# A change to a kernel

A Trainium2 kernel in Tile for eight cores. Each change is traced through the code before it is run; then its result is given, and at the end why.

## The inputs

From the reference program:

~~~python
kernel_name = 'mk_xattn_ffn_d1_seqx_r4_b990bf'
~~~

The reference program's inputs, by name, type and shape, before any split over the cores:

~~~text
x: bfloat16 [4, 512, 512]
ctx_2048: bfloat16 [4, 1024, 512]
L0_xattn_Wq: bfloat16 [512, 512]
L0_xattn_Wg: bfloat16 [512, 512]
L0_xattn_bg: bfloat16 [512]
L0_xattn_Wkv: bfloat16 [1024, 512]
L0_xattn_Wo: bfloat16 [512, 512]
L0_ffn_Wr: bfloat16 [512, 8]
L0_ffn_We: bfloat16 [8, 512, 512]
L0_ffn_be: bfloat16 [8, 512]
~~~

## The kernel

This version passes the check below.

~~~python
import contextlib
from concourse import bass, mybir
from concourse.libnrt import (
    PhysicalAddress,
    get_dma_mask_from_physical,
    logical_to_physical_core_id,
)
BF = mybir.dt.bfloat16
F32 = mybir.dt.float32
AF = mybir.ActivationFunctionType
ALU = mybir.AluOpType
WARM = 16
WARM2 = 6
EPS2_HI = 134.0 * 2.0**-26
def input_shard_spec():
    return {
        "x": (("core_a", "core_b"), "hbm", None),
        "ctx_2048": (("core_a", "core_b"), "hbm", None),
    }
def kernel(tc, ins, outs):
    ET = mybir.EngineType
    with tc.manual_schedule(engines={ET.PE, ET.Activation, ET.DVE, ET.SP, ET.Pool}):
        _body(tc, ins, outs)
def _body(tc, ins, outs):
    nc = tc.nc
    out = outs[0]
    x, ctx = ins["x"], ins["ctx_2048"]
    Wq, Wg, bg = ins["L0_xattn_Wq"], ins["L0_xattn_Wg"], ins["L0_xattn_bg"]
    Wkv, Wo = ins["L0_xattn_Wkv"], ins["L0_xattn_Wo"]
    Wr, We, be = ins["L0_ffn_Wr"], ins["L0_ffn_We"], ins["L0_ffn_be"]
    groups = [list(range(8))]
    with (
        tc.sbuf_pool(name="const", bufs=1) as cp,
        tc.sbuf_pool(name="work", bufs=2) as wp,
        tc.psum_pool(name="ps", bufs=4) as pp,
        contextlib.ExitStack() as es,
    ):
        def mm_tile(shape, name):
            return pp.tile(shape, F32, tag="mm", bufs=4, name=name)
        def tp_tile(shape, name, dt=BF):
            return pp.tile(shape, dt, tag="tp", bufs=2, name=name)
        wkT = cp.tile([128, 4, 512], BF, name="wkT")
        wvT = cp.tile([128, 4, 512], BF, name="wvT")
        wqT = cp.tile([128, 4, 512], BF, name="wqT")
        wgT = cp.tile([128, 4, 512], BF, name="wgT")
        xT = cp.tile([128, 4, 256], BF, name="xT")
        woT = cp.tile([128, 4, 512], BF, name="woT")
        ctxT = cp.tile([128, 4, 512], BF, name="ctxT")
        ctx_sb = cp.tile([128, 4, 512], BF, name="ctx_sb")
        x_sb = cp.tile([128, 2, 512], BF, name="x_sb")
        wo_sb = cp.tile([128, 4, 512], BF, name="wo_sb")
        we_sb = [cp.tile([128, 4, 512], BF, name=f"we_sb{e}") for e in range(8)]
        wr_sb = cp.tile([128, 4, 8], BF, name="wr_sb")
        be_sb = cp.tile([16, 512], BF, name="be_sb")
        bg4 = cp.tile([4, 128], BF, name="bg4")
        def rows(ap):
            return ap.rearrange("(j p) d -> p j d", p=128)
        def load_T(dst, src, r0, r1, d0=0):
            nc.sync.dma_start(out=dst[:, :, d0 : d0 + r1 - r0], in_=src[r0:r1, :], transpose=True)
        ctx_r = rows(ctx[0])
        nc.sync.dma_start(out=ctx_sb[:, 0, :], in_=ctx_r[:, 0, :])
        nc.scalar.dma_start(out=ctx_sb[:, 1, :], in_=ctx_r[:, 1, :])
        load_T(wkT, Wkv, 0, 256)
        load_T(wkT, Wkv, 256, 512, 256)
        load_T(wvT, Wkv, 512, 1024)
        load_T(xT, x[0], 0, 256)
        load_T(wqT, Wq, 0, 512)
        load_T(wgT, Wg, 0, 512)
        load_T(woT, Wo, 0, 512)
        nc.sync.dma_start(out=wo_sb[:], in_=rows(Wo))
        def load_expert(e, after=None):
            ld = nc.sync.dma_start(out=we_sb[e][:], in_=rows(We[e]))
            if after is not None:
                tc.add_manual_dep(
                    ld.ins, after.ins.name,
                    mybir.DependencyInfo(mybir.DependencyClass.Sync, mybir.DependencyReason.DATA),
                    reason="the exchange goes first on the DMA engines")
        ident = cp.tile([128, 128], BF, name="ident")
        ones = cp.tile([128, 128], BF, name="ones")
        mhalf = cp.tile([128, 1], F32, name="mhalf")
        nc.vector.memset(ones[:], 1.0)
        nc.vector.memset(mhalf[:], -0.5)
        nc.gpsimd.affine_select(
            out=ident[:], in_=ones[:], compare_op=ALU.is_equal, fill=0.0, base=0,
            pattern=[[-1, 128]], channel_multiplier=1,
        )
        nc.gpsimd.dma_start(out=ctx_sb[:, 2:4, :], in_=ctx_r[:, 2:4, :])
        bd = cp.tile([128, 4, 128], BF, name="bd")
        ksc = cp.tile([128, 64], BF, name="ksc")
        nc.vector.memset(ksc[:], 0.0)
        nc.vector.memset(bd[:], 0.0)
        eps_p = cp.tile([2, 32], BF, name="eps_p")
        nc.vector.memset(eps_p[:], 2e-6 - EPS2_HI)
        nc.vector.memset(eps_p[0:1, :], EPS2_HI)
        va = [cp.tile([128, 16, 33], BF, name=f"va{s}") for s in range(4)]
        for s in range(4):
            nc.gpsimd.memset(va[s][:, :, 32:33], 1.0)
        nmean_w = cp.tile([128, 128], BF, name="nmean_w")
        nc.vector.memset(nmean_w[:], -1.0 / 512.0)
        mean_w = cp.tile([128, 1], BF, name="mean_w")
        nc.vector.memset(mean_w[:], 1.0 / 512.0)
        wrx = cp.tile([128, 4, 18], BF, name="wrx")
        nc.vector.memset(wrx[:, :, 8:9], 1.0 / 512.0)
        nc.vector.memset(wrx[:, :, 17:18], 0.0)
        nc.gpsimd.memset(be_sb[:], 0.0)
        nc.sync.dma_start(out=be_sb[0:8, :], in_=be[:, :])
        nc.gpsimd.dma_start(out=x_sb[:, 0, :], in_=rows(x[0])[:, 0, :])
        hsel = cp.tile([16, 16, 32], BF, name="hsel")
        nc.gpsimd.tensor_copy(out=hsel[:], in_=ident[0:16, 0:16].unsqueeze(2).to_broadcast([16, 16, 32]))
        sel = cp.tile([16, 8, 128], BF, name="sel")
        nc.gpsimd.tensor_copy(out=sel[:], in_=ident[0:16, 8:16].unsqueeze(2).to_broadcast([16, 8, 128]))
        nc.gpsimd.dma_start(out=x_sb[:, 1, :], in_=rows(x[0])[:, 1, :])
        warm = mm_tile([128, 128], "warm")
        for _ in range(WARM):
            nc.tensor.matmul(warm[:], lhsT=ones[:], rhs=ones[:], start=True, stop=True)
        dve_pid = nc.vector.partition_id()
        def evac(eng, dst, src):
            if eng == "v":
                nc.vector.tensor_copy(out=dst, in_=src)
            else:
                nc.scalar.copy(out=dst, in_=src)
        def transpose_rows(src, dst, eng):
            ps = tp_tile([128, 4, 128], "tp_ps")
            for dt in range(4):
                nc.tensor.transpose(ps[:, dt, :], src[:, dt * 128 : dt * 128 + 128], ident[:])
            evac(eng, dst, ps[:])
        chunks = [(0, 0, 256), (0, 256, 256), (1, 0, 256), (1, 256, 128), (1, 384, 64), (1, 448, 64)]
        mark = cp.tile([128, 1], F32, name="mark")
        kva = cp.tile([128, 8, 132], BF, name="kva")
        allr = [cp.tile([128, 7, n], BF, name=f"allr{c}") for c, (t, f0, n) in enumerate(chunks)]
        kvpool = tc.psum_pool(name="kvpool", bufs=1)
        kp_ = kvpool.__enter__()
        kvps = kp_.tile([128, 4, 33], F32, name="kvps")
        def k_mm(s, kp=None, f0=0, n=512):
            kp = kp or mm_tile([128, 512], "kp")
            for dt in range(4):
                nc.tensor.matmul(
                    kp[:, f0 : f0 + n], lhsT=ctxT[:, dt, s * 128 : s * 128 + 128], rhs=wkT[:, dt, f0 : f0 + n],
                    start=dt == 0, stop=dt == 3)
            return kp
        def k_exp(kp):
            ek = wp.tile([128, 512], BF, name="ek")
            nc.scalar.activation(ek[:], kp[:], AF.Exp)
            return ek
        def k_ev(kp):
            return k_phi(kp, k_exp(kp))
        def k_phi(kp, ek):
            rk = wp.tile([128, 512], BF, name="rk")
            nc.vector.tensor_scalar(out=rk[:], in0=ek[:], scalar1=1.0, scalar2=None, op0=ALU.min)
            kf = wp.tile([128, 512], BF, name="kf", bufs=4)
            nc.vector.scalar_tensor_tensor(out=kf[:], in0=kp[:], scalar=0.0, in1=rk[:], op0=ALU.max, op1=ALU.add)
            return kf
        def v_tile(s):
            vp = mm_tile([128, 16, 32], "vp")
            for dt in range(4):
                nc.tensor.matmul(vp[:], lhsT=ctxT[:, dt, s * 128 : s * 128 + 128], rhs=wvT[:, dt, :], start=dt == 0, stop=dt == 3)
            nc.scalar.copy(out=va[s][:, :, 0:32], in_=vp[:])
        def kv_acc(s, kf):
            for g in range(4):
                for j in range(4):
                    h = 4 * g + j
                    nc.tensor.matmul(
                        kvps[32 * j : 32 * j + 32, g, :], lhsT=kf[:, h * 32 : h * 32 + 32], rhs=va[s][:, h, :],
                        start=(s == 0 and g == 0), stop=(s == 3), skip_group_check=True,
                    )
        mv = cp.tile([128, 2, 2], F32, name="mv")
        mr3 = cp.tile([128, 2, 3], BF, name="mr3")
        xcT = cp.tile([128, 4, 256], BF, name="xcT")
        xnT = cp.tile([128, 4, 256], BF, name="xnT")
        sums = cp.tile([128, 2], F32, name="sums")
        nmean = cp.tile([128, 1], F32, name="nmean")
        def mean_parts(t):
            nc.gpsimd.tensor_copy(out=mr3[:, t, 0:1], in_=mv[:, t, 0:1])
            nc.gpsimd.tensor_tensor(out=mr3[:, t, 1:2], in0=mv[:, t, 0:1], in1=mr3[:, t, 0:1], op=ALU.subtract)
        def rstd(t):
            with nc.allow_low_precision("rstd is a matmul operand"):
                nc.gpsimd.tensor_tensor(out=mr3[:, t, 2:3], in0=mv[:, t, 1:2], in1=mhalf[:], op=ALU.pow)
        def stats_dve(t):
            st = wp.tile([128, 6], F32, name="bn_st")
            nc.vector.bn_stats(out=st[:], in_=x_sb[:, t, :])
            nc.vector.bn_aggr(out=mv[:, t, :], in_=st[:])
            mean_parts(t)
            nc.gpsimd.tensor_scalar_add(mv[:, t, 1:2], mv[:, t, 1:2], 1e-5)
            rstd(t)
        def sum_act(t):
            junk = wp.tile([128, 512], BF, name="junk")
            nc.scalar.activation(junk[:], x_sb[:, t, :], AF.Identity, accum_out=sums[:, 0:1])
            nc.gpsimd.tensor_scalar(out=nmean[:], in0=sums[:, 0:1], scalar1=-1.0 / 512.0, scalar2=None, op0=ALU.mult)
            nc.gpsimd.tensor_scalar(out=mv[:, t, 0:1], in0=sums[:, 0:1], scalar1=1.0 / 512.0, scalar2=None, op0=ALU.mult)
            mean_parts(t)
        def var_act(t):
            junk = wp.tile([128, 512], BF, name="junk")
            nc.scalar.activation(junk[:], x_sb[:, t, :], AF.Square, bias=nmean[:], scale=1.0, accum_out=sums[:, 1:2])
            nc.gpsimd.tensor_scalar(
                out=mv[:, t, 1:2], in0=sums[:, 1:2], scalar1=1.0 / 512.0, scalar2=1e-5, op0=ALU.mult, op1=ALU.add)
            rstd(t)
        def spread_stats(t):
            sp = tp_tile([128, 2, 128], "sp", F32)
            for i in range(2):
                nc.tensor.matmul(sp[:, 0, :], lhsT=mr3[:, t, i : i + 1].to_broadcast([128, 128]), rhs=ident[:], start=i == 0, stop=i == 1)
            nc.tensor.matmul(sp[:, 1, :], lhsT=mr3[:, t, 2:3].to_broadcast([128, 128]), rhs=ident[:], start=True, stop=True)
            rb = wp.tile([128, 128], BF, name="rb")
            nc.scalar.copy(out=rb[:], in_=sp[:, 1, :])
            return sp, rb
        def normalize(t, sp_rb):
            sp, rb = sp_rb
            ts = slice(t * 128, t * 128 + 128)
            nc.vector.tensor_tensor(
                out=xcT[:, :, ts], in0=xT[:, :, ts], in1=sp[:, 0, :].unsqueeze(1).to_broadcast([128, 4, 128]), op=ALU.subtract)
            nc.vector.tensor_tensor(
                out=xnT[:, :, ts], in0=xcT[:, :, ts], in1=rb[:].unsqueeze(1).to_broadcast([128, 4, 128]), op=ALU.mult)
        transpose_rows(ctx_sb[:, 0, :], ctxT[:, :, 0:128], "v")
        transpose_rows(ctx_sb[:, 1, :], ctxT[:, :, 128:256], "a")
        kp0 = k_mm(0, None, 0, 256)
        transpose_rows(ctx_sb[:, 2, :], ctxT[:, :, 256:384], "v")
        kp1 = k_mm(1, None, 0, 256)
        transpose_rows(ctx_sb[:, 3, :], ctxT[:, :, 384:512], "a")
        stats_dve(0)
        kp2 = k_mm(2, None, 0, 256)
        k_mm(0, kp0, 256, 256)
        ek0 = k_exp(kp0)
        kf0 = k_phi(kp0, ek0)
        k_mm(1, kp1, 256, 256)
        ek1 = k_exp(kp1)
        kf1 = k_phi(kp1, ek1)
        sum_act(1)
        k_mm(2, kp2, 256, 256)
        ek2 = k_exp(kp2)
        kf2 = k_phi(kp2, ek2)
        var_act(1)
        nc.gpsimd.dma_start(out=bg4[:], in_=bg.rearrange("(g p) -> g p", p=128))
        nc.gpsimd.dma_start(out=wr_sb[:], in_=rows(Wr))
        kp3 = k_mm(3)
        ek3 = k_exp(kp3)
        n0 = spread_stats(0)
        normalize(0, n0)
        v_tile(0)
        kf3 = k_phi(kp3, ek3)
        v_tile(1)
        n1 = spread_stats(1)
        normalize(1, n1)
        v_tile(2)
        kv_acc(0, kf0)
        kv_acc(1, kf1)
        v_tile(3)
        kv_acc(2, kf2)
        qf = cp.tile([128, 4, 256], BF, name="qf")
        th = cp.tile([128, 4, 256], BF, name="th")
        def q_mm(g2, ggs, qp=None):
            qp = qp or mm_tile([128, 2, 256], "qp")
            for gg in ggs:
                g = g2 * 2 + gg
                for dt in range(4):
                    nc.tensor.matmul(qp[:, gg, :], lhsT=wqT[:, dt, g * 128 : g * 128 + 128], rhs=xnT[:, dt, :], start=dt == 0, stop=dt == 3)
            return qp
        def q_exp(qp):
            eq = wp.tile([128, 2, 256], BF, name="eq")
            nc.scalar.activation(eq[:], qp[:], AF.Exp)
            return eq
        def q_phi(g2, qp, eq):
            rq = wp.tile([128, 2, 256], BF, name="rq")
            nc.vector.tensor_scalar(out=rq[:], in0=eq[:], scalar1=1.0, scalar2=None, op0=ALU.min)
            nc.vector.scalar_tensor_tensor(out=qf[:, 2 * g2 : 2 * g2 + 2, :], in0=qp[:], scalar=0.0, in1=rq[:], op0=ALU.max, op1=ALU.add)
        def g_mm(g2, ggs, gp=None):
            gp = gp or mm_tile([128, 2, 256], "gp")
            for gg in ggs:
                for dt in range(4):
                    nc.tensor.matmul(
                        gp[:, gg, :], lhsT=wgT[:, dt, (g2 * 2 + gg) * 128 : (g2 * 2 + gg) * 128 + 128], rhs=xnT[:, dt, :],
                        start=dt == 0, stop=dt == 3)
            return gp
        def g_tanh(g, gp):
            nc.scalar.activation(th[:, g, :], gp[:, g % 2, :], AF.Tanh, bias=bgT[:, g : g + 1], scale=0.5)
        woc = cp.tile([128, 4, 512], BF, name="woc")
        def center(g, eng):
            if eng == "a":
                nc.scalar.activation(woc[:, g, :], woT[:, g, :], AF.Identity, bias=ncm[:, g, :], scale=1.0)
            else:
                e = nc.vector if eng == "v" else nc.gpsimd
                e.tensor_scalar(out=woc[:, g, :], in0=woT[:, g, :], scalar1=ws[:, g, 8:9], scalar2=None, op0=ALU.subtract)
        qp0 = q_mm(0, [0, 1])
        eq0 = q_exp(qp0)
        kv_acc(3, kf3)
        kvc = cp.tile([128, 4, 33], BF, name="kvc")
        nc.vector.tensor_copy(out=kvc[:], in_=kvps[:])
        kvpool.__exit__(None, None, None)
        cc = es.enter_context(tc.collective(
            replica_groups=groups, shared_outs=[kva[:]] + [a[:] for a in allr], sems=1 + len(chunks)))
        inc = cc.remote_dma_broadcast_einops(
            kva[:], kvc[:].rearrange("p g e -> p (g e)"), remote_sem=cc.sems[0], repeat="R p f -> S p R f")
        sent = nc.gpsimd.memset(mark[:], 0.0)
        cc.wait_inc(cc.sems[0], inc, acquire=[kva[:]])
        load_expert(0, sent)
        for e in range(1, 8):
            load_expert(e)
        qp1 = q_mm(1, [0, 1])
        eq1 = q_exp(qp1)
        bgT = cp.tile([128, 4], F32, name="bgT")
        bps = tp_tile([128, 4], "bps")
        nc.tensor.transpose(bps[:], bg4[:], ident[0:4, 0:4])
        nc.scalar.mul(bgT[:], bps[:], 0.5)
        cps = tp_tile([128, 8], "cps", F32)
        for dt in range(4):
            nc.tensor.matmul(cps[:], lhsT=nmean_w[:], rhs=wr_sb[:, dt, :], start=dt == 0, stop=dt == 3)
        wrc = wp.tile([128, 4, 8], F32, name="wrc")
        nc.vector.tensor_tensor(
            out=wrc[:], in0=wr_sb[:], in1=cps[:].unsqueeze(1).to_broadcast([128, 4, 8]), op=ALU.add)
        nc.vector.tensor_copy(out=wrx[:, :, 0:8], in_=wrc[:])
        nc.vector.tensor_tensor(out=wrx[:, :, 9:17], in0=wrc[:], in1=wrx[:, :, 0:8], op=ALU.subtract)
        q_phi(0, qp0, eq0)
        wms = tp_tile([128, 4, 18], "wms", F32)
        for g in range(4):
            for o in range(4):
                nc.tensor.matmul(
                    wms[:, g, :], lhsT=wo_sb[:, o, g * 128 : g * 128 + 128], rhs=wrx[:, o, :],
                    start=g == 0 and o == 0, stop=o == 3, skip_group_check=True)
        ws = cp.tile([128, 4, 9], F32, name="ws")
        wow = cp.tile([128, 4, 18], BF, name="wow")
        ncm = cp.tile([128, 4, 1], F32, name="ncm")
        nc.vector.tensor_reduce(
            out=ws[:], in_=wms[:].rearrange("p g (k c) -> p g c k", k=2), axis=mybir.AxisListType.X, op=ALU.add)
        nc.gpsimd.tensor_scalar(out=ncm[:], in0=ws[:, :, 8:9], scalar1=-1.0, scalar2=None, op0=ALU.mult)
        nc.gpsimd.tensor_copy(out=wow[:, :, 0:9], in_=ws[:])
        nc.gpsimd.tensor_tensor(out=wow[:, :, 9:18], in0=ws[:], in1=wow[:, :, 0:9], op=ALU.subtract)
        center(0, "p")
        center(1, "a")
        gp0 = g_mm(0, [0, 1])
        g_tanh(0, gp0)
        g_tanh(1, gp0)
        gp1 = g_mm(1, [0])
        q_phi(1, qp1, eq1)
        center(3, "p")
        kvs = cp.tile([128, 4, 33], BF, name="kvs")
        pair = (dve_pid // 2) * 2
        nc.vector.tensor_tensor(
            out=kvs[:].rearrange("p g e -> p (g e)"), in0=kva[:, bass.ds(pair, 1), :].rearrange("p o f -> p (o f)"),
            in1=kva[:, bass.ds(pair + 1, 1), :].rearrange("p o f -> p (o f)"), op=ALU.add)
        for j in range(4):
            p = slice(32 * j, 32 * j + 32)
            nc.vector.tensor_scalar(
                out=ksc[p, j : j + 61 : 20], in0=kvs[p, :, 32:33].rearrange("p g o -> p (g o)"),
                scalar1=2.0, scalar2=None, op0=ALU.mult)
        for j in range(4):
            p = slice(32 * j, 32 * j + 32)
            evac("v", bd[p, :, 32 * j : 32 * j + 32], kvs[p, :, 0:32])
        oppool = tc.psum_pool(name="oppool", bufs=1)
        op_ = oppool.__enter__()
        ops = [op_.tile([128, 512], F32, name=f"op{t}") for t in range(2)]
        agT = cp.tile([128, 4, 256], BF, name="agT")
        def recip_z():
            dn = tp_tile([128, 2, 16], "dn", F32)
            nc.tensor.matmul(
                dn[:].rearrange("p t h -> p (t h)"), lhsT=ones[0:2, :], rhs=eps_p[:], start=True, stop=False, skip_group_check=True)
            for t in range(2):
                for g in range(4):
                    nc.tensor.matmul(
                        dn[:, t, :], lhsT=qf[:, g, t * 128 : t * 128 + 128], rhs=ksc[:, g * 16 : g * 16 + 16],
                        start=False, stop=g == 3, skip_group_check=True)
            zr = wp.tile([128, 2, 16], BF, name="zr")
            with nc.allow_low_precision("z is a matmul operand"):
                nc.vector.reciprocal(out=zr[:], in_=dn[:])
            return zr
        def transpose_z(zr):
            zps = tp_tile([16, 2, 128], "zps")
            for t in range(2):
                nc.tensor.transpose(zps[:, t, :], zr[:, t, :], ident[:])
            zT = wp.tile([16, 256], BF, name="zT")
            nc.scalar.copy(out=zT[:], in_=zps[:].rearrange("h t s -> h (t s)"))
            return zT
        def att_num(h):
            num = mm_tile([128, 2, 256], "num")
            for gg in range(2):
                nc.tensor.matmul(num[:, gg, :], lhsT=bd[:, 2 * h + gg, :], rhs=qf[:, 2 * h + gg, :], start=True, stop=True)
            return num
        def att_gate(h, num):
            tg = wp.tile([128, 2, 256], F32, name="tg")
            nc.vector.scalar_tensor_tensor(
                out=tg[:], in0=th[:, 2 * h : 2 * h + 2, :], scalar=1.0, in1=num[:], op0=ALU.add, op1=ALU.mult)
            return tg
        def att_zb(h, zT):
            zb = mm_tile([128, 2, 256], "zb")
            for gg in range(2):
                g = 2 * h + gg
                nc.tensor.matmul(
                    zb[:, gg, :], lhsT=hsel[:, 4 * g : 4 * g + 4, :].rearrange("k h e -> k (h e)"), rhs=zT[:], start=True, stop=True)
            return zb
        def att_z(h, tg, zb):
            nc.vector.tensor_tensor(out=agT[:, 2 * h : 2 * h + 2, :], in0=tg[:], in1=zb[:], op=ALU.mult)
        x2ps = [op[:].rearrange("p (o s) -> p o s", s=128) for op in ops]
        x2Ts, lgs, rss, lgps, sqs = {}, {}, {}, {}, {}
        def lg_x(t):
            lgps[t] = tp_tile([128, 18], "lg", F32)
            for dt in range(4):
                nc.tensor.matmul(
                    lgps[t][:], lhsT=xT[:, dt, t * 128 : t * 128 + 128], rhs=wrx[:, dt, :], start=dt == 0, stop=False)
        def lg_a(t):
            for g in range(4):
                nc.tensor.matmul(lgps[t][:], lhsT=agT[:, g, t * 128 : t * 128 + 128], rhs=wow[:, g, :], start=False, stop=g == 3)
        def o_proj(t, h):
            for o in range(4):
                for g in (2 * h, 2 * h + 1):
                    nc.tensor.matmul(
                        x2ps[t][:, o, :], lhsT=woc[:, g, o * 128 : o * 128 + 128], rhs=agT[:, g, t * 128 : t * 128 + 128],
                        start=g == 0 and o == 0, stop=g == 3, skip_group_check=True)
        def add_x(t):
            x2T = wp.tile([128, 4, 128], BF, name="x2T")
            nc.vector.tensor_tensor(out=x2T[:], in0=x2ps[t], in1=xcT[:, :, t * 128 : t * 128 + 128], op=ALU.add)
            x2Ts[t] = x2T
        def square(t):
            sq = wp.tile([128, 4, 128], BF, name="sq")
            nc.scalar.activation(sq[:], x2Ts[t][:], AF.Square)
            sqs[t] = sq
        def var(t):
            vps = tp_tile([128, 1], "vps", F32)
            for o in range(4):
                nc.tensor.matmul(vps[:], lhsT=sqs[t][:, o, :], rhs=mean_w[:], start=o == 0, stop=o == 3)
            ve = wp.tile([128, 1], F32, name="bn_ve")
            nc.vector.tensor_scalar_add(ve[:], vps[:], 1e-5)
            rs = wp.tile([128, 1], F32, name="bn_rs")
            nc.gpsimd.tensor_tensor(out=rs[:], in0=ve[:], in1=mhalf[:], op=ALU.pow)
            rss[t] = rs
        def residual(t):
            for o in range(4):
                nc.tensor.matmul(
                    ops[t][:, o * 128 : o * 128 + 128], lhsT=x2Ts[t][:, o, :], rhs=ident[:],
                    start=o == 0, stop=False, skip_group_check=True)
        zr = recip_z()
        num0 = att_num(0)
        tg0 = att_gate(0, num0)
        zT = transpose_z(zr)
        g_mm(1, [1], gp1)
        g_tanh(2, gp1)
        g_tanh(3, gp1)
        center(2, "a")
        zb0 = att_zb(0, zT)
        att_z(0, tg0, zb0)
        num1 = att_num(1)
        tg1 = att_gate(1, num1)
        zb1 = att_zb(1, zT)
        lg_x(0)
        lg_x(1)
        o_proj(0, 0)
        o_proj(1, 0)
        att_z(1, tg1, zb1)
        gts, gbs = {}, {}
        def router(t):
            lg = wp.tile([128, 9], F32, name="lgs")
            nc.vector.tensor_reduce(
                out=lg[:], in_=lgps[t][:].rearrange("p (k c) -> p c k", k=2), axis=mybir.AxisListType.X, op=ALU.add)
            lgs[t] = lg
            lg = lgs[t][:, 0:8]
            m8 = wp.tile([128, 8], F32, name="m8")
            nc.vector.max(out=m8[:], in_=lg)
            lc = wp.tile([128, 8], F32, name="lc")
            nc.vector.tensor_scalar(out=lc[:], in0=lg, scalar1=m8[:, 0:1], scalar2=None, op0=ALU.subtract)
            yield
            nc.vector.memset(m8[:, 2:8], 3.0e38)
            mr = wp.tile([128, 8], F32, name="mr")
            nc.vector.match_replace(out=mr[:], in_to_replace=m8[:], in_values=lg, imm_value=-3.0e38)
            yield
            rs = rss[t]
            ex = wp.tile([128, 8], F32, name="ex")
            nc.scalar.activation(ex[:], lc[:], AF.Exp, scale=rs[:])
            yield
            ge = wp.tile([128, 8], F32, name="ge")
            sm = wp.tile([128, 1], F32, name="sm")
            nc.vector.scalar_tensor_tensor(out=ge[:], in0=mr[:], scalar=-2.9e38, in1=ex[:], op0=ALU.is_lt, op1=ALU.mult, accum_out=sm[:])
            rsm = wp.tile([128, 1], F32, name="rsm")
            nc.vector.reciprocal(out=rsm[:], in_=sm[:])
            g16 = wp.tile([128, 16], BF, name="g16")
            gt = wp.tile([128, 8], F32, name="gt")
            nc.vector.tensor_scalar(out=g16[:, 0:8], in0=ge[:], scalar1=rsm[:], scalar2=None, op0=ALU.mult)
            nc.vector.tensor_scalar(out=g16[:, 8:16], in0=ge[:], scalar1=rsm[:], scalar2=rs[:], op0=ALU.mult, op1=ALU.mult)
            if t == 0:
                nc.vector.tensor_scalar(out=gt[:], in0=ge[:], scalar1=rsm[:], scalar2=rs[:], op0=ALU.mult, op1=ALU.mult)
            gts[t], gbs[t] = gt, g16
            yield
        def gates_tr(t):
            gtp = tp_tile([16, 128], "gtp")
            nc.tensor.transpose(gtp[:], gbs[t][:], ident[:])
            gT = wp.tile([16, 128], BF, name="gT")
            nc.scalar.copy(out=gT[:], in_=gtp[:])
            gTs[t] = gT
        def bias_acc(t):
            nc.tensor.matmul(ops[t][:], lhsT=gTs[t][:], rhs=be_sb[:], start=False, stop=False, skip_group_check=True)
        gTs, gbcs, gxs = {}, [cp.tile([128, 8, 128], BF, name=f"gbc{t}") for t in range(2)], {}
        g_dram = nc.dram_tensor([8, 128], BF)
        def spread(t, h):
            gp = tp_tile([128, 4, 128], "gbp", F32)
            for e in range(4):
                nc.tensor.matmul(gp[:, e, :], lhsT=sel[:, 4 * h + e, :], rhs=gTs[t][:], start=True, stop=True)
            nc.scalar.copy(out=gbcs[t][:, 4 * h : 4 * h + 4, :], in_=gp[:])
        def scale_in(t, e):
            gx = wp.tile([128, 4, 128], BF, name="gx", bufs=12)
            nc.vector.tensor_tensor(
                out=gx[:], in0=x2Ts[t][:], in1=gbcs[t][:, e, :].unsqueeze(1).to_broadcast([128, 4, 128]), op=ALU.mult)
            gxs[t, e] = gx
        def acc_mm(t, e, f0=0, n=512):
            for dt in range(4):
                nc.tensor.matmul(
                    ops[t][:, f0 : f0 + n], lhsT=gxs[t, e][:, dt, :], rhs=we_sb[e][:, dt, f0 : f0 + n],
                    start=False, stop=(e == 7 and dt == 3), skip_group_check=True)
        res = [cp.tile([128, n], BF, name=f"res{c}") for c, (t, f0, n) in enumerate(chunks)]
        chain = []
        def exp_mm(e, between=None):
            ep = mm_tile([128, 512], "ep")
            for dt in range(4):
                if dt == 3 and between is not None:
                    between()
                nc.tensor.matmul(ep[:], lhsT=x2Ts[0][:, dt, :], rhs=we_sb[e][:, dt, :], start=dt == 0, stop=dt == 3)
            return ep
        def exp_evac(e, ep):
            acc = wp.tile([128, 512], F32, name="acc", bufs=3)
            if e == 0:
                nc.vector.tensor_scalar(out=acc[:], in0=ep[:], scalar1=gts[0][:, 0:1], scalar2=None, op0=ALU.mult)
            else:
                nc.vector.scalar_tensor_tensor(
                    out=acc[:], in0=ep[:], scalar=gts[0][:, e : e + 1], in1=chain[-1][:], op0=ALU.mult, op1=ALU.add)
            chain.append(acc)
        o_proj(0, 1)
        add_x(0)
        lg_a(0)
        r0, r1 = router(0), router(1)
        next(r0)
        next(r0)
        square(0)
        o_proj(1, 1)
        add_x(1)
        lg_a(1)
        square(1)
        ep0 = exp_mm(0, lambda: var(0))
        residual(0)
        next(r1)
        next(r1)
        next(r0)
        ep1 = exp_mm(1)
        residual(1)
        var(1)
        next(r0)
        next(r1)
        ep2 = exp_mm(2)
        gates_tr(0)
        next(r1)
        exp_evac(0, ep0)
        bias_acc(0)
        spread(0, 1)
        exp_evac(1, ep1)
        gates_tr(1)
        nc.scalar.dma_start(out=g_dram[:, :], in_=gTs[1][8:16, :])
        nc.scalar.dma_start(out=gbcs[1][:], in_=g_dram[:, :].unsqueeze(0).to_broadcast([128, 8, 128]))
        ep3 = exp_mm(3)
        scale_in(0, 4)
        scale_in(0, 5)
        bias_acc(1)
        scale_in(0, 6)
        scale_in(0, 7)
        exp_evac(2, ep2)
        acc_mm(0, 4)
        acc1 = wp.tile([128, 256], F32, name="acc1")
        nc.scalar.activation(acc1[:], ops[1][:, 256:512], AF.Identity, bias=lgs[1][:, 8:9], scale=1.0)
        exp_evac(3, ep3)
        acc_mm(0, 5)
        acc_mm(0, 6)
        acc_mm(0, 7)
        for e in range(4):
            scale_in(1, e)
        for c in range(2):
            f = slice(256 * c, 256 * c + 256)
            nc.vector.scalar_tensor_tensor(
                out=res[c][:], in0=ops[0][:, f], scalar=lgs[0][:, 8:9], in1=chain[-1][:, f], op0=ALU.add, op1=ALU.add)
        for e in range(4, 8):
            scale_in(1, e)
        for e in range(8):
            acc_mm(1, e, 0, 256)
        nc.vector.tensor_scalar(out=res[2][:], in0=ops[1][:, 0:256], scalar1=lgs[1][:, 8:9], scalar2=None, op0=ALU.add)
        for c in range(3, len(chunks)):
            _, f0, n = chunks[c]
            ep = mm_tile([128, n], "epl")
            for e in range(8):
                for dt in range(4):
                    nc.tensor.matmul(
                        ep[:], lhsT=gxs[1, e][:, dt, :], rhs=we_sb[e][:, dt, f0 : f0 + n],
                        start=(e == 0 and dt == 0), stop=(e == 7 and dt == 3))
            nc.vector.tensor_tensor(out=res[c][:], in0=ep[:], in1=acc1[:, f0 - 256 : f0 - 256 + n], op=ALU.add)
        for arm in tc.SwitchCoreId([mybir.EngineType.Pool], n=512):
            rank = arm.logical % 8
            root = logical_to_physical_core_id(arm.logical - rank, arm.node_id_4, trn_type="TRN2")
            pa = PhysicalAddress.from_phys(root, node_id=arm.node_id_4)
            if rank:
                mask = get_dma_mask_from_physical(arm.pa.phys, root)
                for c in range(len(chunks)):
                    cc.remote_dma(allr[c][:, rank - 1, :], res[c][:], remote_sem=cc.sems[1 + c],
                                  pid=pa.pnc, routing_id=pa.rid, dma_engine_mask=mask)
            else:
                cc.wait_entry_barrier(synchronizes=[a[:] for a in allr])
                masks = [
                    get_dma_mask_from_physical(
                        logical_to_physical_core_id(arm.logical + r, arm.node_id_4, trn_type="TRN2"), root)
                    for r in range(1, 8)
                ]
                tot = sum(bin(m).count("1") for m in masks)
                for c in range(len(chunks)):
                    cc.wait_inc(cc.sems[1 + c], tot, acquire=[allr[c][:]])
        es.close()
        o_r = out.rearrange("b (h t p) f -> p (b h) t f", h=2, t=2, p=128)
        pid = nc.partition_id()
        with tc.If(pid == 0):
            for c, (t, f0, n) in enumerate(chunks):
                nc.sync.dma_start(out=o_r[:, 0, t, f0 : f0 + n], in_=res[c][:])
                nc.sync.dma_start(out=o_r[:, 1:8, t, f0 : f0 + n], in_=allr[c][:])
        oppool.__exit__(None, None, None)
~~~

## The check

Each version is built for the chip and then run in the instruction-level simulator with its race detector on. The run must end, and the outputs must be finite and agree with the reference within bounds. A version can fail by a data race, a semaphore race, a deadlock, NaN or inf, wrong values, a read of memory that it has not written, or a refusal by the build. The simulator fills memory that was never written with NaN and refuses most reads of bytes that still belong to an earlier tile. Tile gives a tile its slot at its first write; tiles of one tag take their slots in the order in which the code first writes them, while other ready work may be reordered; a deadlock over slots is found when the kernel is built.

## Change 1, to the kernel above

~~~diff
--- before.py
+++ after.py
@@ -223,13 +223,14 @@
         k_mm(1, kp1, 256, 256)
         ek1 = k_exp(kp1)
         kf1 = k_phi(kp1, ek1)
+        nc.gpsimd.dma_start(out=wr_sb[:], in_=rows(Wr))
         sum_act(1)
         k_mm(2, kp2, 256, 256)
         ek2 = k_exp(kp2)
         kf2 = k_phi(kp2, ek2)
         var_act(1)
         nc.gpsimd.dma_start(out=bg4[:], in_=bg.rearrange("(g p) -> g p", p=128))
-        nc.gpsimd.dma_start(out=wr_sb[:], in_=rows(Wr))
+        nc.gpsimd.remote_dma_hostgen_rebase()
         kp3 = k_mm(3)
         ek3 = k_exp(kp3)
         n0 = spread_stats(0)
@@ -242,6 +243,14 @@
         v_tile(2)
         kv_acc(0, kf0)
         kv_acc(1, kf1)
+        cps = tp_tile([128, 8], "cps", F32)
+        for dt in range(4):
+            nc.tensor.matmul(cps[:], lhsT=nmean_w[:], rhs=wr_sb[:, dt, :], start=dt == 0, stop=dt == 3)
+        wrc = wp.tile([128, 4, 8], F32, name="wrc")
+        nc.vector.tensor_tensor(
+            out=wrc[:], in0=wr_sb[:], in1=cps[:].unsqueeze(1).to_broadcast([128, 4, 8]), op=ALU.add)
+        nc.vector.tensor_copy(out=wrx[:, :, 0:8], in_=wrc[:])
+        nc.vector.tensor_tensor(out=wrx[:, :, 9:17], in0=wrc[:], in1=wrx[:, :, 0:8], op=ALU.subtract)
         v_tile(3)
         kv_acc(2, kf2)
         qf = cp.tile([128, 4, 256], BF, name="qf")
@@ -299,14 +308,6 @@
         bps = tp_tile([128, 4], "bps")
         nc.tensor.transpose(bps[:], bg4[:], ident[0:4, 0:4])
         nc.scalar.mul(bgT[:], bps[:], 0.5)
-        cps = tp_tile([128, 8], "cps", F32)
-        for dt in range(4):
-            nc.tensor.matmul(cps[:], lhsT=nmean_w[:], rhs=wr_sb[:, dt, :], start=dt == 0, stop=dt == 3)
-        wrc = wp.tile([128, 4, 8], F32, name="wrc")
-        nc.vector.tensor_tensor(
-            out=wrc[:], in0=wr_sb[:], in1=cps[:].unsqueeze(1).to_broadcast([128, 4, 8]), op=ALU.add)
-        nc.vector.tensor_copy(out=wrx[:, :, 0:8], in_=wrc[:])
-        nc.vector.tensor_tensor(out=wrx[:, :, 9:17], in0=wrc[:], in1=wrx[:, :, 0:8], op=ALU.subtract)
         q_phi(0, qp0, eq0)
         wms = tp_tile([128, 4, 18], "wms", F32)
         for g in range(4):
~~~

### Trace

1. The hunks in order.
 - Hunk 1 moves `nc.gpsimd.dma_start(out=wr_sb[:], in_=rows(Wr))` up the Pool queue, ahead of `sum_act(1)`. It also adds `nc.gpsimd.remote_dma_hostgen_rebase()` after the `bg4` load, with no operands.
 - Hunk 2 puts the `cps` tile (tag `tp`, F32), four matmuls, `wrc` and the two `wrx` writes between `kv_acc(1, kf1)` and `v_tile(3)`.
 - Hunk 3 removes the same block from after the `bgT` transpose.

2. Names and first reads in the moved block. `nmean_w` gets its memset near the top, before the warm-up. `wr_sb` is written by the moved DMA, now earlier in program order than its readers, the `cps` matmuls and the DVE add. Tile places the wait on that DMA's completion from the tracked read-after-write. `wrx` columns 8 and 17 come from memsets near the top, columns 0:8 and 9:17 from the moved block. The first reader, the `wms` matmuls with `rhs=wrx[:, o, :]`, still follows all four writes. No read meets unwritten bytes.

3. Does the `tp` ring, with two slots, still turn? First writes ran `sp`(0), `sp`(1), `bps`, `cps`, `wms`; they now run `sp`(0), `sp`(1), `cps`, `bps`, `wms`.
 - `cps` takes the slot of `sp`(0). Its readers are the `rb` copy on ScalarE and the subtract in `normalize(0, n0)` on DVE, both issued before the new block.
 - `bps` takes the slot of `sp`(1), read by the `rb` copy and by `normalize(1, n1)`, also earlier.
 - `wms` takes the slot of `cps`, whose only reader is the `wrc` add, now earlier still.
 - `dn` takes the slot of `bps`, freed by `nc.scalar.mul(bgT...)`; after that the sequence is the old one.
No tile waits for a reader placed behind it.

4. Could the in-order engine queues wait on each other? PE reaches `cps` after `kv_acc(1)`, which needs `kf1` (DVE, earlier) and `va[1]` (ScalarE copy, earlier). DVE reaches the `wrc` add after `normalize(1)`, whose inputs are PE `spread_stats(1)` and ScalarE `rb`, both before `cps`. PE then goes to `v_tile(3)`, whose `vp` takes an `mm` slot; the `mm` order is unchanged, and the slot's previous readers are older `k_phi` and ScalarE copies that need nothing from `cps`. The `cps` wait on the Wr load depends on Pool, which issues that DMA before `sum_act(1)` and needs nothing from PE there. All arrows point backwards, so no cycle.

5. PSUM banks. `mm` 4, `tp` 2, `kvps` 1: seven banks, and later `mm` 4, `tp` 2, `op` 2: eight. Does the `start=dt == 0` of `cps` clear the open `kvps` group between `kv_acc(1)` and `kv_acc(2)`? The Trainium skill's PSUM page says `first_mm` clears bits only over the bank containing its output; `kvps` has its own bank, tiles being padded to one. The open sum keeps its bits.

6. Operands: the add has one PSUM input (`cps`) and one SBUF input; the matmuls write F32 into PSUM from BF operands of shapes [128,128] and [128,8]. `wrc` has a single allocation in the `wp` pool. The arithmetic is the removed block word for word, so values do not change. The removed lines held no explicit wait.

7. Pool neighbours. The Wr load sits between `rstd(0)` and the `nmean` ops of `sum_act(1)`; it writes only `wr_sb`, which no one touches earlier. Its descriptors may be delayed by DVE's use of the shared port, which is time, not order.

8. Is `remote_dma_hostgen_rebase()` harmful? It takes no tile and stands before `tc.collective` opens, on the same Pool queue that later issues `remote_dma_broadcast_einops`. The printed code names no buffer or semaphore for it, and its body is left out. Pool order places it before the collective's sends, where a preparation of descriptors for remote DMA would belong. Nothing printed pairs it with a counter: `cc.sems[0]` still waits for `inc` and the result semaphores for `tot`, both computed after it. No failure follows from a printed line.

9. Weighing: the data moves close in steps 2 to 6. The riskiest new access is the `cps` write into the slot of `sp`(0), closed by `normalize(0, n0)` standing earlier. The one open item is the unseen rebase call, where a refusal or an effect on the exchange would be first. The forecast is a pass.

Verdict before the run: it passes the check (chance of passing: 80 in 100).

### Result

The version passed the check.

## Why change 1 passed

A near version read memory that it had not written, or went out of bounds:

~~~text
concourse.bass_interp.WorkerFailure: Worker process crashed during simulation: 1 (exit code 1), 2 (exit code 1), 3 (exit code 1), 4 (exit code 1), 5 (exit code 1), 6 (exit code 1), 7 (exit code 1), 8 (exit code 1)
Worker 1 raised RuntimeError: Attempt to read data for sbuf tensor qf_407 (id: 74) accessed memory that's uninitialized
(The other workers' errors are in this exception's `raised`, and on stderr.)
~~~

From that version to this one:

~~~diff
--- before.py
+++ after.py
@@ -309,4 +309,5 @@
         nc.tensor.transpose(bps[:], bg4[:], ident[0:4, 0:4])
         nc.scalar.mul(bgT[:], bps[:], 0.5)
+        q_phi(0, qp0, eq0)
         wms = tp_tile([128, 4, 18], "wms", F32)
         for g in range(4):
~~~

The change lifts the `cps`/`wrc`/`wrx` block out from between the `bgT` scaling and `q_phi(0, qp0, eq0)`. The easiest break is losing that neighbouring call with the block. `q_phi(0, ...)` alone writes `qf[:, 0:2, :]`; `q_phi(1, qp1, eq1)` writes only `qf[:, 2:4, :]`. The retained line `q_phi(0, qp0, eq0)` keeps the first half written before `recip_z` uses `lhsT=qf[:, g, ...]` for g = 0 and 1, and before `att_num(0)` uses it as `rhs`.

The near version differs by exactly that one line, and all eight workers crashed; the one error printed, from worker 1, is "sbuf tensor qf_407 ... accessed memory that's uninitialized". The message does not name the reading instruction; likely it is the g = 0 matmul of `recip_z`, the first reader in program order. The rule, from the check's text, is that a version can fail by a read of memory that it has not written.

The moved block itself holds because `wr_sb`'s load stands ahead of it (as it would have from its old place, before `kp3 = k_mm(3)`), `nmean_w` and the memset columns of `wrx` are written near the top, and all `wrx` writes still precede the `wms` matmuls. In the two-slot `tp` ring, `cps` follows `sp`(0), whose readers `rb` and `normalize(0, n0)` stand earlier.

The trace in hindsight. The forecast was right. Steps 2 to 6 decided it: first writers, the `tp` ring, queue order and the `kvps` bank. Step 3 lists "`bps`, `cps`, `wms`" turning into "`cps`, `bps`, `wms`", and the slot holders recount correctly. Step 2 is false in one detail: the first reader of `wrx` is not the `wms` matmuls but the moved block's own last subtract, with `in1=wrx[:, :, 0:8]`; it follows the copy that writes those columns, so the conclusion stands. Step 8 rested on the unseen body of `remote_dma_hostgen_rebase()`; the pass shows that the build accepts it here and that this run's exchange survives it, while its effect on a chip is not run. The trace never looked at `q_phi(0, qp0, eq0)`, the line next to the removed block on which the near version fell; step 2 followed only the names inside the moved block.

To carry over. When a block is moved away from beside a call that fills part of a tile, check that the call is still there and that every slice of that tile, such as `qf[:, 0:2, :]`, has a writer before its first reader.
